# Bottleneck tail unit: new placement of the shared row's activations and projection weights, 64-by-64 tiling of the first pointwise matmuls, finer PSUM waits before the depthwise taps

A Trainium2 kernel in raw Bass, reviewed for correctness before it was run.

## The reference

~~~python
import numpy as np
import jax
import jax.numpy as jnp
def _softmax(x, axis=-1):
    return jax.nn.softmax(x, axis=axis)
def _gelu(x):
    return jax.nn.gelu(x, approximate=True)
def _silu(x):
    return jax.nn.silu(x)
def _sigmoid(x):
    return jax.nn.sigmoid(x)
def _layernorm(x, axis=-1, eps=1e-05):
    m = jnp.mean(x, axis=axis, keepdims=True)
    v = jnp.var(x, axis=axis, keepdims=True)
    return (x - m) / jnp.sqrt(v + eps)
def _scatter_add(tgt, idx, src, axis=0):
    return tgt.at[idx].add(src)
def _segment_sum(src, seg, n):
    return jax.ops.segment_sum(src, seg, n)
kernel_name = 'mk_conv_seq_d2_conv_nchw96_r2_7472c2'
def setup_inputs(seed: int=0):
    np.random.seed(seed)
    _w = jnp.asarray
    def _rec_inputs():
        import jax
        import jax.numpy as jnp
        _gk = jax.random.key(seed)
        x = -0.0001667 + 0.9999 * jax.random.normal(jax.random.fold_in(_gk, 1), (8, 48, 96, 96), jnp.float32)
        return x
    x = _rec_inputs()
    def _L0_conv_setup():
        import jax, jax.numpy as jnp
        import numpy as np
        from jax import lax
        B, C, H, W = (8, 48, 96, 96)
        HC = 48
        EPS = 1e-05
        def _convlstm_scan(x_rows, w_mid, b, reverse):
            hc = w_mid.shape[0] // 4
            dn = ('NCH', 'OIH', 'NCH')
            def step(carry, xr):
                h, c = carry
                inp = jnp.concatenate([xr, h], axis=1)
                gates = lax.conv_general_dilated(inp, w_mid, (1,), 'SAME', dimension_numbers=dn) + b[None, :, None]
                i, f, g, o = jnp.split(gates, 4, axis=1)
                c2 = jax.nn.sigmoid(f) * c + jax.nn.sigmoid(i) * jnp.tanh(g)
                h2 = jax.nn.sigmoid(o) * jnp.tanh(c2)
                return ((h2, c2), h2)
            z = jnp.zeros((x_rows.shape[1], hc, x_rows.shape[3]), x_rows.dtype)
            _, hs = lax.scan(step, (z, z), x_rows, reverse=reverse)
            return hs
        key = jax.random.key(seed)
        ks = jax.random.split(key, 6)
        s = 0.05
        x = jax.random.normal(ks[0], (B, C, H, W), jnp.float32)
        w_f = jax.random.normal(ks[1], (4 * HC, C + HC, 3, 3), jnp.float32) * s
        b_f = jnp.zeros((4 * HC,), jnp.float32)
        w_b = jax.random.normal(ks[2], (4 * HC, C + HC, 3, 3), jnp.float32) * s
        b_b = jnp.zeros((4 * HC,), jnp.float32)
        w_proj = jax.random.normal(ks[3], (C, 2 * HC), jnp.float32) * s
        gamma = jnp.ones((C,), jnp.float32)
        beta = jnp.zeros((C,), jnp.float32)
        return {'x': x, 'w_f': w_f, 'b_f': b_f, 'w_b': w_b, 'b_b': b_b, 'w_proj': w_proj, 'gamma': gamma, 'beta': beta}
    _L0_conv_all = _L0_conv_setup()
    _L0_conv_in = {k: v for k, v in _L0_conv_all.items() if k in ('w_f', 'b_f', 'w_b', 'b_b', 'w_proj', 'gamma', 'beta')}
    del _L0_conv_all
    def _L1_conv_setup():
        import jax, jax.numpy as jnp
        import numpy as np
        from jax import lax
        INP, HID, OUP = (48, 288, 48)
        BUDGET = 0.5
        EPS = 1e-05
        def _bn(x, g, b, m, v):
            scale = (g / jnp.sqrt(v + EPS))[None, :, None, None]
            return x * scale + (b - m * g / jnp.sqrt(v + EPS))[None, :, None, None]
        def _conv1x1(x, w):
            return jnp.einsum('oi,bihw->bohw', w, x)
        def _dwconv3x3(x, w):
            c = x.shape[1]
            return lax.conv_general_dilated(x, w, window_strides=(1, 1), padding='SAME', dimension_numbers=('NCHW', 'OIHW', 'NCHW'), feature_group_count=c)
        def _maxpool3x3(m):
            return lax.reduce_window(m, -jnp.inf, lax.max, (1, 1, 3, 3), (1, 1, 1, 1), 'SAME')
        key = jax.random.key(seed)
        ks = jax.random.split(key, 16)
        d = {}
        d['x'] = jax.random.normal(ks[0], (16, INP, 56, 56), jnp.float32)
        d['w_pw1'] = jax.random.normal(ks[1], (HID, INP), jnp.float32) * 0.1
        d['bn1_g'] = jax.random.uniform(ks[2], (HID,), jnp.float32)
        d['bn1_b'] = jax.random.normal(ks[3], (HID,), jnp.float32) * 0.1
        d['bn1_m'] = jax.random.normal(ks[4], (HID,), jnp.float32) * 0.1
        d['bn1_v'] = jax.random.uniform(ks[5], (HID,), jnp.float32) + 0.5
        d['w_dw'] = jax.random.normal(ks[6], (HID, 1, 3, 3), jnp.float32) * 0.2
        d['bnd_g'] = jax.random.uniform(ks[7], (HID,), jnp.float32)
        d['bnd_b'] = jax.random.normal(ks[8], (HID,), jnp.float32) * 0.1
        d['bnd_m'] = jax.random.normal(ks[9], (HID,), jnp.float32) * 0.1
        d['bnd_v'] = jax.random.uniform(ks[10], (HID,), jnp.float32) + 0.5
        d['w_pw2'] = jax.random.normal(ks[11], (OUP, HID), jnp.float32) * 0.05
        d['bn2_g'] = jax.random.uniform(ks[12], (OUP,), jnp.float32)
        d['bn2_b'] = jax.random.normal(ks[13], (OUP,), jnp.float32) * 0.1
        d['bn2_m'] = jax.random.normal(ks[14], (OUP,), jnp.float32) * 0.1
        d['bn2_v'] = jax.random.uniform(ks[15], (OUP,), jnp.float32) + 0.5
        k2 = jax.random.split(jax.random.fold_in(key, 1), 2)
        d['w_mask'] = jax.random.normal(k2[0], (1, INP), jnp.float32) * 0.3
        d['b_mask'] = jnp.zeros((1,), jnp.float32)
        d['w_sal'] = jax.random.normal(k2[1], (HID, INP), jnp.float32) * 0.3
        d['b_sal'] = jnp.zeros((HID,), jnp.float32)
        return d
    _L1_conv_all = _L1_conv_setup()
    _L1_conv_in = {k: v for k, v in _L1_conv_all.items() if k in ('w_pw1', 'bn1_g', 'bn1_b', 'bn1_m', 'bn1_v', 'w_dw', 'bnd_g', 'bnd_b', 'bnd_m', 'bnd_v', 'w_pw2', 'bn2_g', 'bn2_b', 'bn2_m', 'bn2_v', 'w_mask', 'b_mask', 'w_sal', 'b_sal')}
    del _L1_conv_all
    return {'x': x, 'L0_conv_w_f': _L0_conv_in['w_f'], 'L0_conv_b_f': _L0_conv_in['b_f'], 'L0_conv_w_b': _L0_conv_in['w_b'], 'L0_conv_b_b': _L0_conv_in['b_b'], 'L0_conv_w_proj': _L0_conv_in['w_proj'], 'L0_conv_gamma': _L0_conv_in['gamma'], 'L0_conv_beta': _L0_conv_in['beta'], 'L1_conv_w_pw1': _L1_conv_in['w_pw1'], 'L1_conv_bn1_g': _L1_conv_in['bn1_g'], 'L1_conv_bn1_b': _L1_conv_in['bn1_b'], 'L1_conv_bn1_m': _L1_conv_in['bn1_m'], 'L1_conv_bn1_v': _L1_conv_in['bn1_v'], 'L1_conv_w_dw': _L1_conv_in['w_dw'], 'L1_conv_bnd_g': _L1_conv_in['bnd_g'], 'L1_conv_bnd_b': _L1_conv_in['bnd_b'], 'L1_conv_bnd_m': _L1_conv_in['bnd_m'], 'L1_conv_bnd_v': _L1_conv_in['bnd_v'], 'L1_conv_w_pw2': _L1_conv_in['w_pw2'], 'L1_conv_bn2_g': _L1_conv_in['bn2_g'], 'L1_conv_bn2_b': _L1_conv_in['bn2_b'], 'L1_conv_bn2_m': _L1_conv_in['bn2_m'], 'L1_conv_bn2_v': _L1_conv_in['bn2_v'], 'L1_conv_w_mask': _L1_conv_in['w_mask'], 'L1_conv_b_mask': _L1_conv_in['b_mask'], 'L1_conv_w_sal': _L1_conv_in['w_sal'], 'L1_conv_b_sal': _L1_conv_in['b_sal']}
def reference(x, L0_conv_w_f, L0_conv_b_f, L0_conv_w_b, L0_conv_b_b, L0_conv_w_proj, L0_conv_gamma, L0_conv_beta, L1_conv_w_pw1, L1_conv_bn1_g, L1_conv_bn1_b, L1_conv_bn1_m, L1_conv_bn1_v, L1_conv_w_dw, L1_conv_bnd_g, L1_conv_bnd_b, L1_conv_bnd_m, L1_conv_bnd_v, L1_conv_w_pw2, L1_conv_bn2_g, L1_conv_bn2_b, L1_conv_bn2_m, L1_conv_bn2_v, L1_conv_w_mask, L1_conv_b_mask, L1_conv_w_sal, L1_conv_b_sal):
    import jax
    import jax.numpy as jnp
    def _L0_conv_ref(x, w_f, b_f, w_b, b_b, w_proj, gamma, beta):
        import jax, jax.numpy as jnp
        import numpy as np
        from jax import lax
        B, C, H, W = (8, 48, 96, 96)
        HC = 48
        EPS = 1e-05
        def _convlstm_scan(x_rows, w_mid, b, reverse):
            hc = w_mid.shape[0] // 4
            dn = ('NCH', 'OIH', 'NCH')
            def step(carry, xr):
                h, c = carry
                inp = jnp.concatenate([xr, h], axis=1)
                gates = lax.conv_general_dilated(inp, w_mid, (1,), 'SAME', dimension_numbers=dn) + b[None, :, None]
                i, f, g, o = jnp.split(gates, 4, axis=1)
                c2 = jax.nn.sigmoid(f) * c + jax.nn.sigmoid(i) * jnp.tanh(g)
                h2 = jax.nn.sigmoid(o) * jnp.tanh(c2)
                return ((h2, c2), h2)
            z = jnp.zeros((x_rows.shape[1], hc, x_rows.shape[3]), x_rows.dtype)
            _, hs = lax.scan(step, (z, z), x_rows, reverse=reverse)
            return hs
        xr = jnp.transpose(x, (2, 0, 1, 3))
        hs_f = _convlstm_scan(xr, w_f[:, :, 1, :], b_f, reverse=False)
        hs_b = _convlstm_scan(xr, w_b[:, :, 1, :], b_b, reverse=True)
        feats = jnp.concatenate([hs_f, hs_b], axis=2)
        feats = jnp.transpose(feats, (1, 2, 0, 3))
        y = jnp.einsum('oc,bchw->bohw', w_proj, feats)
        mu = jnp.mean(y, axis=(0, 2, 3))
        var = jnp.var(y, axis=(0, 2, 3))
        yn = (y - mu[None, :, None, None]) * lax.rsqrt(var + EPS)[None, :, None, None]
        y = gamma[None, :, None, None] * yn + beta[None, :, None, None]
        return jax.nn.relu(y) + x
    def _L1_conv_ref(x, w_pw1, bn1_g, bn1_b, bn1_m, bn1_v, w_dw, bnd_g, bnd_b, bnd_m, bnd_v, w_pw2, bn2_g, bn2_b, bn2_m, bn2_v, w_mask, b_mask, w_sal, b_sal):
        import jax, jax.numpy as jnp
        import numpy as np
        from jax import lax
        INP, HID, OUP = (48, 288, 48)
        BUDGET = 0.5
        EPS = 1e-05
        def _bn(x, g, b, m, v):
            scale = (g / jnp.sqrt(v + EPS))[None, :, None, None]
            return x * scale + (b - m * g / jnp.sqrt(v + EPS))[None, :, None, None]
        def _conv1x1(x, w):
            return jnp.einsum('oi,bihw->bohw', w, x)
        def _dwconv3x3(x, w):
            c = x.shape[1]
            return lax.conv_general_dilated(x, w, window_strides=(1, 1), padding='SAME', dimension_numbers=('NCHW', 'OIHW', 'NCHW'), feature_group_count=c)
        def _maxpool3x3(m):
            return lax.reduce_window(m, -jnp.inf, lax.max, (1, 1, 3, 3), (1, 1, 1, 1), 'SAME')
        logits = _conv1x1(x, w_mask) + b_mask[None, :, None, None]
        mask = (logits >= 0).astype(x.dtype)
        mask_dilate = _maxpool3x3(mask)
        pooled = jnp.mean(x, axis=(2, 3))
        s = jax.nn.sigmoid(pooled @ w_sal.T + b_sal)
        k = int(round(BUDGET * HID))
        thr = lax.top_k(s, k)[0][:, -1:]
        vector = (s >= thr).astype(x.dtype)
        h = jax.nn.relu(_bn(_conv1x1(x, w_pw1), bn1_g, bn1_b, bn1_m, bn1_v)) * mask_dilate
        h = h * vector[:, :, None, None]
        h = jax.nn.relu(_bn(_dwconv3x3(h, w_dw), bnd_g, bnd_b, bnd_m, bnd_v)) * mask
        h = h * vector[:, :, None, None]
        h = _bn(_conv1x1(h, w_pw2), bn2_g, bn2_b, bn2_m, bn2_v) * mask
        return x + h
    def _gn(v, G=32, eps=1e-05):
        B_, C_, H_, W_ = v.shape
        g = v.reshape(B_, G, C_ // G, H_, W_)
        m = jnp.mean(g, axis=(2, 3, 4), keepdims=True)
        s = jnp.var(g, axis=(2, 3, 4), keepdims=True)
        return ((g - m) / jnp.sqrt(s + eps)).reshape(v.shape)
    def _ln_c(v, eps=1e-06):
        m = jnp.mean(v, axis=1, keepdims=True)
        s = jnp.var(v, axis=1, keepdims=True)
        return (v - m) / jnp.sqrt(s + eps)
    def _ln_t(v, eps=1e-05):
        m = jnp.mean(v, axis=-1, keepdims=True)
        s = jnp.var(v, axis=-1, keepdims=True)
        return (v - m) / jnp.sqrt(s + eps)
    def _to_tokens(v):
        B_, C_, H_, W_ = v.shape
        return v.reshape(B_, C_, H_ * W_).transpose(0, 2, 1)
    def _from_tokens(t, like):
        B_, C_, H_, W_ = like.shape
        return t.transpose(0, 2, 1).reshape(B_, C_, H_, W_)
    x = _L0_conv_ref(x, L0_conv_w_f, L0_conv_b_f, L0_conv_w_b, L0_conv_b_b, L0_conv_w_proj, L0_conv_gamma, L0_conv_beta)
    x = _L1_conv_ref(x, L1_conv_w_pw1, L1_conv_bn1_g, L1_conv_bn1_b, L1_conv_bn1_m, L1_conv_bn1_v, L1_conv_w_dw, L1_conv_bnd_g, L1_conv_bnd_b, L1_conv_bnd_m, L1_conv_bnd_v, L1_conv_w_pw2, L1_conv_bn2_g, L1_conv_bn2_b, L1_conv_bn2_m, L1_conv_bn2_v, L1_conv_w_mask, L1_conv_b_mask, L1_conv_w_sal, L1_conv_b_sal)
    return x
_drawn_inputs = setup_inputs
def setup_inputs(seed=0):
    import zlib
    import numpy as np
    out = dict(_drawn_inputs(seed))
    spreads = {'L0_conv_b_f': (0.0, 0.1),
     'L0_conv_b_b': (0.0, 0.1),
     'L0_conv_gamma': (1.0, 0.2),
     'L0_conv_beta': (0.0, 0.1),
     'L1_conv_b_sal': (0.0, 0.8)}
    factors = {'L1_conv_w_pw1': 3.386,
     'L1_conv_bn1_g': 3.775,
     'L1_conv_bn1_b': 8.0,
     'L1_conv_bn1_m': 8.0,
     'L1_conv_bn1_v': 8.0,
     'L1_conv_bnd_g': 4.882,
     'L1_conv_bnd_b': 3.637,
     'L1_conv_bnd_m': 6.275,
     'L1_conv_bnd_v': 8.0,
     'L1_conv_bn2_g': 2.881,
     'L1_conv_bn2_v': 8.0,
     'L1_conv_w_sal': 3.112}
    for name, (base, spread) in spreads.items():
        noise = np.random.default_rng([zlib.crc32(name.encode()), seed]).standard_normal(out[name].shape)
        drawn = base * np.exp(spread * noise) if base else spread * noise
        out[name] = jnp.asarray(drawn.astype(out[name].dtype))
    for name, factor in factors.items():
        out[name] = (out[name] * factor).astype(out[name].dtype)
    return out
~~~

## The kernel before

This version passed the check below.

Parts that the change does not touch are left out, as marked.

~~~python
from contextlib import ExitStack
import numpy as np
import concourse.bass as bass
from concourse import mybir
F32 = mybir.dt.float32
F32R = mybir.dt.float32r
I32 = mybir.dt.int32
BF16 = mybir.dt.bfloat16
ACT = mybir.ActivationFunctionType
ALU = mybir.AluOpType
AX = mybir.AxisListType
B, C, H, W = 8, 48, 96, 96
HB = B // 2
HC = 48
HID = 288
P = 128
LO, HI = 0, 64
PX = H * W
NH = HB * W
WP = W + 2
HG = 96
NG = HID // HG
TOPK = 144
EPS = 1e-5
S1, T1, TAP, SD, TD, W2, NPAR = 0, 1, 2, 11, 12, 13, 64
UNITS = 3
UC = 64
CH = 8
CPX = CH * W
NCH = H // CH
X1_PART = 16 * W
X_PARTS = HB * PX // X1_PART
KEPT = 7
KEPT_PX = 2 * B * W
HEAD = 64
IN_TAIL = (H - HEAD) * HB * W // KEPT_PX
CONSTS = 3 * P + HG + 2 * UNITS * UC
ROW_B = B
P_IMAGES = (0, 4, 1, 5, 2, 6)
D_UNITS = (ROW_B, 3, 7)
D_IMAGES = D_UNITS[1:]
GROUPS = (0, 1, 3, 2)
W_A = 0
W_B = W_A + HB * P
W_DG = W_B + HB * 32
W_P2 = W_DG + len(P_IMAGES) * 9 * 32
FOLDED = 2 + 64
W_D2 = W_P2 + len(P_IMAGES) * 2 * FOLDED
W_B2 = W_D2 + len(D_IMAGES) * 64
W_PRM = W_B2 + 2 * P
W_PRB = W_PRM + 13 * (B + 1)
W_ZT = W_PRB + 4
WCOLS = W_ZT + 1
H1_PX = (CH + 2) * WP
SHARED = max((2 * KEPT - IN_TAIL) * KEPT_PX, WCOLS + 5 * H1_PX + CPX)
def carved(shared, at, *shape):
    size = 1
    for n in shape:
        size *= n
# ... lines 60 to 64 left out
    return flat.rearrange("p (n a b c) -> p n a b c", n=shape[0], a=shape[1], b=shape[2])
def y_rows(y, lanes, pair, lo, hi):
    head, tail = y
    runs = []
# ... lines 69 to 73 left out
    return [(at, ap, ap.shape[1] * W) for at, ap in runs]
def y_flat(y, lanes, pair, at, count):
    head, tail = y
    part, base = (head, 0) if at < HEAD * W else (tail, HEAD * W)
# ... lines 78 to 80 left out
def kept_place(pair):
    return pair if pair < KEPT else pair - H // 2 + 2 * KEPT
def at_least(eng, sem, value):
    if not isinstance(value, int) or value > 0:
        eng.wait_ge(sem, value)
def recurrence(nc, x_steps, w_gates, w_kinds, h_rows, x_lanes, x_parts, x_copied, h_kept, w_proj, wp, wp_loaded):
    STEPS = H
    SETS = 8
    FULL = B * WP
    XC = 16
    XR = C - XC
    KEEP = 40.0
    with ExitStack() as ctx:
        def sb(name, shape, dt=F32):
            return ctx.enter_context(nc.sbuf_tensor(name, shape, dt))
        def sem(name):
            return ctx.enter_context(nc.semaphore(name))
# ... lines 98 to 113 left out
        gates = [[ctx.enter_context(nc.psum_tensor(f"gates{p}{d}", [P, 2, 512], F32)) for d in range(2)] for p in range(2)]
# ... lines 115 to 141 left out
        def load_weights(eng, d):
            def src(row, lanes_by, count, tap, taps):
                a = w_gates[row:row + 1, 1 + tap, 2 * d:2 * d + 2, :]
                return bass.AP(tensor=a.tensor, offset=a.offset, ap=[[lanes_by * 28 * P, count]] + taps + [[1, 2 * P]])
# ... lines 146 to 150 left out
            for n in range(2):
                eng.dma_start(w_raw[base + n:base + 32:2, 3:6], src(even, 2, 16, 0, each)).then_inc(w_loaded[d], 16)
                eng.dma_start(w_raw[base + 32 + n:base + 64:2, 3:6], src(last, 1, 16, 0, each)).then_inc(w_loaded[d], 16)
            both = [[4 * P, 2]]
            eng.dma_start(w_raw[base:base + 32, 6], src(even, 2, 16, 0, both)).then_inc(w_loaded[d], 16)
            eng.dma_start(w_raw[base + 32:base + 64, 6], src(last, 1, 16, 0, both)).then_inc(w_loaded[d], 16)
            eng.dma_start(w_raw[base:base + 16, 7], src(even, 2, 16, 2, [])).then_inc(w_loaded[d], 16)
            eng.dma_start(w_raw[base + 16:base + 32, 7], src(last, 1, 16, 2, [])).then_inc(w_loaded[d], 16)
            eng.dma_start(w_raw[base + 32:base + 34, 7], w_gates[96:98, 0, 2 * d:2 * d + 2, :]).then_inc(w_loaded[d], 16)
        @block.sync
        def _(sp):
# ... lines 162 to 178 left out
            def store_h(i, e):
                for d in range(2):
# ... lines 181 to 185 left out
                    else:
                        to = h_rows[two, own, row]
                    sp.dma_start(to, h_new[e][own]).then_inc(h_stored[e], 16)
            load_raw(0, 0)
            sp.wait_ge(dve_clear, 1)
            a = w_kinds[0:1, 1, 0:1]
            ones = bass.AP(tensor=a.tensor, offset=a.offset, ap=[[4, HI], [1, 1]])
            sp.dma_start(minus[1:P:2], ones, allow_slow_non_contiguous=True).then_inc(minus_loaded, 16)
            for d in range(2):
                sp.dma_start(h_new[1][HI * d + HC:HI * d + HI], x_steps[0, HI * d:HI * d + XC]).then_inc(first_in, 16)
# ... lines 196 to 198 left out
            for e in range(2):
# ... lines 200 to 204 left out
                load_raw(2 + e, e)
            def body(i, first=False, raw=True, last=False):
                for e in range(2):
                    t = 2 * i + e
# ... lines 209 to 419 left out
def projection(nc, h_rows, h_kept, wp, wp_loaded, y, stats):
    ROWS, BUFS, BANKS = 2, 4, 8
    HERE = 2 * KEPT
    LOADED = range(KEPT, H // 2 - KEPT)
    ORDER = [("kept", 0), ("kept", 1)]
# ... lines 425 to 429 left out
    USE = {pair: n for n, pair in enumerate(LOADED)}
    AT = {pair: n for n, (kind, pair) in enumerate(ORDER) if kind == "loaded"}
    with ExitStack() as ctx:
        def sem(name):
            return ctx.enter_context(nc.semaphore(name))
        h_in = [ctx.enter_context(nc.sbuf_tensor(f"h_in{n}", [P, ROWS, B, W], F32)) for n in range(BUFS)]
        ps = ctx.enter_context(nc.psum_tensor("proj", [P, BANKS, 512], F32))
# ... lines 437 to 453 left out
        def _(pe):
            pe.wait_ge(wp_loaded, 16)
            for k in range(H):
# ... lines 457 to 464 left out
                for half in range(2):
                    mm = nc.tensor.matmul(ps[64 * half:64 * half + 64, k % BANKS, 0:NH], wp[:],
                                          h[:, k % ROWS, HB * half:HB * half + HB, :],
                                          start=True, stop=True)
                mm.then_inc(row_summed, 1)
        @block.scalar
        def _(act):
# ... lines 472 to 481 left out
def residual(nc, shared, y, stats, consts, norms, x_parts, x_copied, sums, folded, prefetch, w_mask, b_mask, mask_rows, masks_stored,
             cst, ws, bs, par, loaded, place, passes, ident32, half_of):
    PART = X1_PART
    PARTS = X_PARTS
    BUFS = 6
    BLOCK = 512
    BLOCKS = PX // BLOCK
    with ExitStack() as ctx:
        def sb(name, shape, dt=F32):
            return ctx.enter_context(nc.sbuf_tensor(name, shape, dt))
        def sem(name):
            return ctx.enter_context(nc.semaphore(name))
# ... lines 494 to 505 left out
        logits = ctx.enter_context(nc.psum_tensor("logits", [P, 2, BLOCK], F32))
# ... lines 507 to 520 left out
        ps_s = ctx.enter_context(nc.psum_tensor("ps_s", [P, NG, B], F32))
        ps_b = [ctx.enter_context(nc.psum_tensor(f"ps_b{n}", [P, 512], F32)) for n in range(2)]
        ps_p = ctx.enter_context(nc.psum_tensor("ps_p", [P, NG, B], F32))
        ps_z = ctx.enter_context(nc.psum_tensor("ps_z", [P, C], F32))
        ps_t = ctx.enter_context(nc.psum_tensor("ps_t", [P, B], F32))
# ... lines 526 to 537 left out
        def _(sp):
# ... lines 539 to 544 left out
            for half in range(2):
                lanes = slice(64 * half, 64 * half + 64)
                sp.dma_start(w_one[lanes, 31:32], w_mask[lanes, 64 * half:64 * half + 1],
                             allow_slow_non_contiguous=True).then_inc(mask_loaded, 16)
            sp.dma_start(limit[:, 0:1], b_mask).then_inc(mask_loaded, 16)
            for i in range(2, PARTS):
# ... lines 551 to 559 left out
        def _(dve):
            count = [0]
            def then(ins):
                count[0] += 1
                ins.then_inc(step, 1)
                dve.wait_ge(step, count[0])
            then(nc.vector.bn_aggr(half_stat[:], stats[:]))
            then(nc.vector.tensor_copy(moments[:, 0:1], half_stat[:, 0:1]))
# ... lines 568 to 574 left out
            nc.vector.tensor_scalar(ratio[:, 0:1], half_stat[:, 0:1], half_stat[:, 0:1], -1.0, ALU.mult,
                                    ALU.mult).then_inc(side_step, 1)
            dve.wait_ge(side_step, 2)
            then(nc.vector.tensor_tensor(nv[:, 0, 7:8], ratio[:, 0:1], half_stat[:, 1:2], ALU.add))
# ... lines 579 to 585 left out
            then(nc.vector.tensor_tensor(folded[:, 0, :], ratio[:], nv[:, 1, :], ALU.mult))
            nc.vector.tensor_tensor(tmp[:], folded[:, 0, :], nv[:, 3, :], ALU.mult).then_inc(side_step, 1)
            dve.wait_ge(side_step, 3)
            then(nc.vector.tensor_tensor(folded[:, 1, :], nv[:, 2, :], tmp[:], ALU.subtract))
            dve.wait_ge(mask_loaded, 48)
            nc.vector.tensor_scalar(limit[:, 1:2], limit[:, 0:1], -1.0, None, ALU.mult).then_inc(limit_ready, 1)
            for i in range(PARTS):
                dve.wait_ge(relued, i + 1)
# ... lines 594 to 597 left out
            dve.wait_ge(added, PARTS)
            nc.vector.tensor_reduce(sums[:], part_sums[:].rearrange("p (n b) -> p b n", b=HB), AX.X, ALU.add).then_inc(sums_ready, 1)
            def do(ins, wait=True):
                d[0] += 1
                ins.then_inc(dve_did, 1)
                if wait:
                    dve.wait_ge(dve_did, d[0])
            dve.wait_ge(loaded, 80)
            nc.vector.tensor_scalar(scales[:], ident[0:C, 0:C], folded[0:C, 0, 6:7], None, ALU.mult).then_inc(scales_ready, 1)
            for g in range(NG):
                do(nc.vector.tensor_copy(par[:, g, S1:T1 + 1], folded[0:HG, :, g]), False)
# ... lines 609 to 616 left out
                                               ALU.is_gt, ALU.add, accum_out=above[:, g, b:b + 1]), False)
                marks["counted", b] = d[0]
            dve.wait_ge(dve_did, d[0])
            do(nc.vector.tensor_scalar(chosen[:], above[:], float(TOPK), None, ALU.is_lt))
            marks["chosen"] = d[0]
            dve.wait_ge(limit_ready, 1)
            dve.wait_ge(logits_done, 1)
            nc.vector.tensor_scalar(masks, logits[:], limit[:, 1:2], None, ALU.is_ge).then_inc(masks_ready, 1)
            nc.vector.tensor_reduce(ident32[:], ident.rearrange("p (k c) -> p c k", k=4), AX.X, ALU.add)
            nc.vector.tensor_reduce(half_of[:], ident.rearrange("p (i h k) -> p h i k", i=HB, h=2), AX.XY, ALU.add)
            dve.wait_ge(pe_did, marks_pe("places", 0))
            do(nc.vector.scalar_tensor_tensor(place[:], ps_p[0:HG], 1.0, chosen[:], ALU.add, ALU.mult))
            do(nc.vector.tensor_scalar(place[:], place[:], -1.0, None, ALU.add))
            do(nc.vector.tensor_reduce(most[:], ps_t[0:HG], AX.X, ALU.max))
            dve.wait_ge(scales_spread, 1)
            for g in range(NG):
                nc.vector.tensor_tensor(par[:, g, W2:W2 + C], par[:, g, W2:W2 + C], ps_z[0:HG], ALU.mult).then_inc(w2_scaled, 1)
            dve.wait_ge(w2_scaled, NG)
            do(nc.vector.tensor_scalar(passes[0:1, 0:1], most[0:1], float(TOPK), 1.0, ALU.is_gt, ALU.add))
        @block.scalar
        def _(act):
# ... lines 638 to 640 left out
            for i in range(PARTS):
                at = own(i)
                nc.scalar.activation(at, at, ACT.Relu, bias=folded[:, 1, 7:8],
                                     scale=folded[:, 0, 7:8]).then_inc(relued, 1)
            act.wait_ge(pe_did, 1)
            for g in range(NG):
                nc.scalar.activation(sal[:, g, :], ps_s[0:HG, g, :], ACT.Sigmoid, bias=bs[:, g:g + 1],
                                     scale=1.0 / PX).then_inc(act_did, 1)
            act.wait_ge(act_did, NG)
            for b in range(B):
# ... lines 651 to 656 left out
        def _(pe):
            pe.wait_ge(pairing_loaded, 16)
            pe.wait_ge(step, 3)
            nc.tensor.matmul(ps, pairing[:], moments[:], start=True, stop=True).then_inc(averaged, 1)
            pe.wait_ge(mask_loaded, 48)
            def block_of(j, pairs):
# ... lines 663 to 668 left out
                if j == BLOCKS - 1 and pairs[-1] == HB - 1:
                    mm.then_inc(logits_done, 1)
            for j in range(BLOCKS - 3):
                if j % 3 == 0:
# ... lines 673 to 675 left out
            for j in range(BLOCKS - 3, BLOCKS):
                block_of(j, (0, 1))
            def did(mm, name):
                mm.then_inc(pe_did, 1)
                t[0] += 1
                assert t[0] == marks_pe(*name), name
# ... lines 682 to 689 left out
            pe.wait_ge(scales_ready, 1)
            nc.tensor.matmul(ps_z[0:HG, :], ones[0:C, 0:HG], scales[:], start=True, stop=True).then_inc(scales_spread, 1)
            for b in range(B):
                pe.wait_ge(spread_ready, b + 1)
# ... lines 694 to 719 left out
def gather(nc, shared, cst, par, w1, place, folded, packs, packs_stored, passes, ident32, half_of):
    ORDER = [pair + HB * half for pair in range(HB) for half in range(2)]
    FOLD = C + 2
    with ExitStack() as ctx:
        def sb(name, shape, dt=F32):
            return ctx.enter_context(nc.sbuf_tensor(name, shape, dt))
        def sem(name):
            return ctx.enter_context(nc.semaphore(name))
# ... lines 728 to 731 left out
        ps_w = [ctx.enter_context(nc.psum_tensor(f"ps_w{n}", [P, 512], F32)) for n in range(2)]
        ps_q = [ctx.enter_context(nc.psum_tensor(f"ps_q{n}", [P, 512], F32)) for n in range(2)]
        ps_tail = ctx.enter_context(nc.psum_tensor("ps_tail", [P, 512], F32))
# ... lines 735 to 739 left out
        ODD = len(P_IMAGES) // 2
        def odd_before(n):
            return min(max(n, 0) // 2, ODD)
        def tile(q):
            return spare if q else wt
        def repeated(ap, count):
            return bass.AP(tensor=ap.tensor, offset=ap.offset, ap=[ap.ap[0], [0, count]] + list(ap.ap[1:]))
        @block.sync
# ... lines 748 to 758 left out
        def _(pool):
            def program(q):
                nc.gpsimd.memset(tile(q)[:, W_B:W_B + HB * 32], 0.0)
                nc.gpsimd.memset(tile(q)[:, W_P2:W_PRM], 0.0).then_inc(cleared, 1)
            program(0)
            n = pool.value_load(passes[0:1, 0:1], min_val=1, max_val=2)
# ... lines 765 to 767 left out
        def _(pe):
            def program(q):
                for k, b in enumerate(ORDER):
                    pair, half = b % HB, b // HB
                    if half == 0:
                        pe.wait_ge(onehot_ready, (B + 1) * q + k + 2)
                        at_least(pe, w1_copied, HB * q + pair - 1)
                        for g in range(NG):
                            for h in range(2):
                                mm = nc.tensor.matmul(ps_w[pair % 2][64 * h:64 * h + 64, 0:TOPK], w1[:, g, :],
                                                      onehot[:, g, pair + HB * h, :], start=(g == 0), stop=(g == NG - 1),
                                                      skip_group_check=True)
                        mm.then_inc(w1_gathered, 1)
                    at_least(pe, params_ready, B * q + k - 1)
                    at_least(pe, copied_out, (B - ODD) * q + max(k - 1, 0) - odd_before(k - 1))
                    at_least(pe, folds_copied, ODD * q + odd_before(k - 1))
                    for g in range(NG):
                        for m in range(2):
                            mm = nc.tensor.matmul(ps_q[k % 2][64 * m:64 * m + 64, 0:NPAR], onehot[:, g, b, 64 * m:64 * m + 64],
                                                  par[:, g, :], start=(g == 0), stop=(g == NG - 1), skip_group_check=True)
                    mm.then_inc(gathered, 1)
                at_least(pe, last_copied, q)
                pe.wait_ge(onehot_ready, (B + 1) * (q + 1))
                for turn in range(2):
                    for g in range(NG):
                        for i in range(HB):
                            lane = 32 * ((i + 2 * turn) % HB)
                            mm = nc.tensor.matmul(ps_tail[lane:lane + 32, NPAR * turn:NPAR * (turn + 1)],
                                                  onehot_b[:, g, i, :, :], par[:, g, :],
                                                  start=(g == 0), stop=(g == NG - 1), skip_group_check=True)
                mm.then_inc(tail_gathered, 1)
            n = pe.value_load(passes[0:1, 0:1], min_val=1, max_val=2)
            program(0)
# ... lines 801 to 803 left out
        def _(act):
            def program(q):
                act.wait_ge(cleared, q + 1)
                for pair in range(HB):
# ... lines 808 to 810 left out
                    for half in range(2):
                        own, to = slice(64 * half, 64 * half + 64), W_B + 32 * pair + 16 * half
                        last = nc.scalar.activation(tile(q)[own, to:to + 16], got[own, P:TOPK], ACT.Copy)
                    last.then_inc(w1_copied, 1)
                    if pair < ODD:
                        k = 2 * pair + 1
# ... lines 817 to 829 left out
        def _(dve):
            def program(q):
# ... lines 832 to 847 left out
                for k, b in enumerate(ORDER):
                    dve.wait_ge(gathered, B * q + k + 1)
                    got = ps_q[k % 2]
                    nc.vector.tensor_copy(w[:, W_PRM + 13 * b:W_PRM + 13 * b + 13], got[:, 0:W2]).then_inc(params_ready, 1)
                    if b in P_IMAGES:
                        u = P_IMAGES.index(b)
# ... lines 854 to 864 left out
                        to = W_DG + 32 * 9 * u
                        nc.vector.tensor_tensor(w[:, to:to + 32 * 9].rearrange("p (t k) -> p t k", t=9),
                                                repeated(ident32[:], 9), taps, ALU.mult).then_inc(diagonal, 1)
                    else:
                        u = D_IMAGES.index(b)
                        nc.vector.tensor_copy(w[:, W_D2 + 64 * u:W_D2 + 64 * u + C], got[:, W2:W2 + C]).then_inc(copied_out, 1)
                dve.wait_ge(tail_gathered, q + 1)
                nc.vector.tensor_copy(w[:, W_PRM + 13 * B:W_PRM + 13 * B + 13], ps_tail[:, 0:W2])
                for turn in range(2):
                    for half in range(2):
                        to = W_B2 + P * turn + 64 * half
                        nc.vector.tensor_scalar(w[:, to:to + C], ps_tail[:, NPAR * turn + W2:NPAR * turn + W2 + C],
                                                half_of[:, half:half + 1], None, ALU.mult)
                for x in range(2):
                    for h in range(2):
                        own = slice(64 * h, 64 * h + 64)
                        turn = x ^ h
                        nc.vector.tensor_copy(w[own, W_PRB + 2 * x:W_PRB + 2 * x + 2],
                                              ps_tail[own, NPAR * turn + SD:NPAR * turn + TD + 1])
                if q == 0:
                    nc.vector.tensor_copy(w[:, W_ZT:W_ZT + 1], folded[:, 1, 6:7]).then_inc(last_copied, 1)
                else:
# ... lines 887 to 891 left out
def bottleneck(nc, shared, y, out_lanes, packs, passes, mask_rows, masks_stored):
    NP, ND, NZ = len(P_IMAGES) // 2, len(D_UNITS), len(GROUPS)
    JOBS = 9
    with ExitStack() as ctx:
        def sb(name, shape, dt=F32):
            return ctx.enter_context(nc.sbuf_tensor(name, shape, dt))
        def sem(name):
            return ctx.enter_context(nc.semaphore(name))
# ... lines 900 to 909 left out
        ps1 = ctx.enter_context(nc.psum_tensor("ps1", [P, 2, 512], F32))
        psd = ctx.enter_context(nc.psum_tensor("psd", [P, 4, 512], F32))
        ps2 = ctx.enter_context(nc.psum_tensor("ps2", [P, 2, 512], F32))
# ... lines 913 to 920 left out
        pw2_done, zm_done = sem("pw2_done"), sem("zm_done")
        def par(unit, col):
            return wt[:, W_PRM + 13 * unit + col:W_PRM + 13 * unit + col + 1]
        def rows(ap):
            return ap.rearrange("p (m r w) -> p m r w", m=2, w=W)
        def window(h1, tap):
            dy, dx = divmod(tap, 3)
            return h1[:, dy:dy + CH, dx:dx + W].rearrange("p (m r) w -> p m r w", m=2)
# ... lines 929 to 932 left out
        FIRST_PAIR, SECOND_PAIR, DVE_PAIR, THIRD_PAIR = 0, 1, 3, 2
        AT = {SECOND_PAIR: 0, DVE_PAIR: 2, THIRD_PAIR: 4, FIRST_PAIR: 6}
# ... lines 935 to 940 left out
        ALL_JOBS = JOBS * NCH
        LATE = group(NCH - 1, NZ - 2)
        LAST = group(NCH - 1, NZ - 1)
        def bank_of(j, n):
            return (ps1[:, n], psd[:, n], psd[:, 2 + n])[j if j < 3 else 0]
        def sums_of(n):
            return ps1 if n == LAST else ps2
        ALL_D, ALL_P, ALL_Z = ND * NCH, NP * NCH, NZ * NCH
# ... lines 949 to 961 left out
        def _(sp):
# ... lines 963 to 981 left out
            with sp.If(npass > 1):
                sp.wait_ge(out_added, 16 * (ALL_Z - 1))
                sp.wait_ge(late_added, 16)
                sp.dma_start(wt[:], packs).then_inc(w_in, 16)
                masks(1)
                sp.wait_ge(w_in, 32)
        @block.tensor
        def _(pe):
            def one_pass(o):
                J, D, PU, Z = ALL_JOBS * o, ALL_D * o, ALL_P * o, ALL_Z * o
                def begin(j, bank):
                    if j not in (1, 2):
                        at_least(pe, relu1_done, 2 * (J + j) + bank)
                def pw1(c, pair, r):
                    j = job(c, pair, r)
                    lo, hi, _ = span(c, r)
                    for half in range(2):
                        own = slice(64 * half, 64 * half + 64)
                        begin(j, half)
                        for at, x1, count in y_rows(y, own, pair, lo, hi):
                            mm = nc.tensor.matmul(bank_of(j, half)[:, at:at + count], wt[own, W_A + P * pair:W_A + P * (pair + 1)],
                                                  x1, start=True, stop=True)
                    mm.then_inc(pw1_done, 1)
                def pw1_b(c):
                    for r in range(2):
                        lo, hi, _ = span(c, r)
                        begin(job_b(c), r)
                        for pair in range(HB):
                            for at, x1, count in y_rows(y, slice(0, P), pair, lo, hi):
                                mm = nc.tensor.matmul(bank_of(job_b(c), r)[32 * pair:32 * pair + 32, at:at + count],
                                                      wt[:, W_B + 32 * pair:W_B + 32 * (pair + 1)],
                                                      x1, start=True, stop=True)
                    mm.then_inc(pw1_done, 1)
                def taps(c, k, these):
                    s = NP * c + k
                    if these[0] == 0:
                        pe.wait_ge(relu1_done, 2 * (J + (job(c, k, 1) if s else job_b(0))) + 3)
                        pe.wait_ge(relu2p_done, 2 * (PU + s) + 1)
                    for tap in these:
                        dy, dx = divmod(tap, 3)
                        for m in range(2):
                            for x in range(2):
                                to = W_DG + 32 * (9 * (2 * k + x) + tap)
                                for i in range(2):
                                    for b in range(2):
                                        own = slice(64 * i + 32 * b, 64 * i + 32 * b + 32)
                                        lane = 64 * m + 32 * (b ^ x)
                                        mm = nc.tensor.matmul(psd[lane:lane + 32, 2 * x + i, 0:NH], wt[own, to:to + 32],
                                                              h1p[2 * (s % 2) + x][own, dy + 4 * m:dy + 4 * m + 4, dx:dx + W],
                                                              start=(tap == 0), stop=(tap == 8), skip_group_check=True)
                    if these[-1] == 8:
                        mm.then_inc(taps_done, 1)
                def pw2(c, g):
                    n, pair = group(c, g), GROUPS[g]
# ... lines 1036 to 1040 left out
                    if pair < NP:
                        s = NP * c + pair
                        pe.wait_ge(relu2p_done, 2 * (PU + s) + 3)
                        for i in range(2):
                            for half in range(2):
                                for m in range(2):
                                    own = slice(64 * m, 64 * m + 64)
                                    to = W_P2 + FOLDED * (2 * (2 * pair + half) + i) + 2
                                    mm = nc.tensor.matmul(to_sums[64 * half:64 * half + 64, m, 0:NH], wt[own, to:to + 64],
                                                          h2p[(2 * s + half) % 3][own, i, :], start=(i == 0), stop=False,
                                                          skip_group_check=True)
                        mm.then_inc(h2p_read, 1)
                    else:
                        pe.wait_ge(relu2_done, D + ND * c + D_UNITS.index(pair + HB) + 2)
                        for m in range(2):
                            for half in range(2):
                                d = D_UNITS.index(pair + HB * half)
                                to = W_D2 + 64 * D_IMAGES.index(pair + HB * half)
                                nc.tensor.matmul(to_sums[64 * half:64 * half + 64, m, 0:NH], wt[:, to:to + 64],
                                                 acc[d][:, m * NH:(m + 1) * NH], start=True, stop=False,
                                                 skip_group_check=True)
                    if pair < NP:
                        pe.wait_ge(relu2_done, D + ND * c + 2)
                    for m in range(2):
                        lane = 32 * ((pair + 2 * m) % HB)
                        mm = nc.tensor.matmul(to_sums[:, m, 0:NH], wt[lane:lane + 32, W_B2 + P * m:W_B2 + P * (m + 1)],
                                              h2b[lane:lane + 32, m, :], start=False, stop=True, skip_group_check=True)
                    mm.then_inc(pw2_done, 1)
                pe.wait_ge(w_in, 16 * o + 16)
                pw1(0, FIRST_PAIR, 0)
                pw1(0, FIRST_PAIR, 1)
                pw1_b(0)
                for c in range(NCH):
                    pw1(c, SECOND_PAIR, 0)
                    if c:
                        pw2(c - 1, 1)
# ... lines 1077 to 1111 left out
        def _(act):
# ... lines 1113 to 1117 left out
            def one_pass(o):
                J, D, PU, Z = ALL_JOBS * o, ALL_D * o, ALL_P * o, ALL_Z * o
# ... lines 1120 to 1125 left out
                def free(b, c):
                    if b in P_IMAGES:
                        act.wait_ge(taps_done, PU + max(pair_of(b, c) - 1, 0) + 1)
                    else:
                        d = ND * c + D_UNITS.index(b)
# ... lines 1131 to 1139 left out
                def relu1(c, pair, r):
                    j = job(c, pair, r)
                    act.wait_ge(pw1_done, J + j + 2)
                    for half in range(2):
                        b = pair + HB * half
                        if r == 0:
                            free(b, c)
                        keep(b, c, r, bank_of(j, half)).then_inc(relu1_done, 1)
                def relu1_b(c):
                    act.wait_ge(pw1_done, J + job_b(c) + 2)
                    free(ROW_B, c)
                    for r in range(2):
                        keep(ROW_B, c, r, bank_of(job_b(c), r)).then_inc(relu1_done, 1)
                def product(c, s, j):
                    d = ND * c + s
# ... lines 1155 to 1159 left out
                    nc.scalar.activation(rows(acc[s][:]), window(h1d[d % 2], 0), ACT.Copy,
                                         scale=par(D_UNITS[s], TAP)).then_inc(prod_done, 1)
                def relu2(c, s):
                    d = ND * c + s
                    act.wait_ge(acc_done, D + d + 2)
                    a = acc[s]
                    if s:
                        b = D_UNITS[s]
                        nc.scalar.activation(a[:], a[:], ACT.Relu, bias=par(b, TD), scale=par(b, SD)).then_inc(relu2_done, 1)
                        return
                    if c:
                        act.wait_ge(pw2_done, Z + group(c - 1, 3) + 2)
                    nc.scalar.activation(h2b[:, 0, :], a[:, 0:NH], ACT.Relu, bias=par(ROW_B, TD), scale=par(ROW_B, SD))
                    for x in range(2):
                        own, to = slice(64 * x, 64 * x + 64), slice(64 * (1 - x), 64 * (1 - x) + 64)
                        col = W_PRB + 2 * x
                        last = nc.scalar.activation(h2b[to, 1, :], a[own, NH:2 * NH], ACT.Relu, bias=wt[own, col + 1:col + 2],
                                                    scale=wt[own, col:col + 1])
                    last.then_inc(relu2_done, 1)
                def relu2p(c, k, x):
                    s = NP * c + k
                    if x == 0:
                        act.wait_ge(taps_done, PU + s + 2)
                    at_least(act, h2p_read, PU + s - 1 + x)
                    for i in range(2):
                        col = W_P2 + FOLDED * (2 * (2 * k + x) + i)
                        last = nc.scalar.activation(h2p[(2 * s + x) % 3][:, i, :], psd[:, 2 * x + i, 0:NH], ACT.Relu,
                                                    bias=wt[:, col + 1:col + 2], scale=wt[:, col:col + 1])
                    last.then_inc(relu2p_done, 1)
                act.wait_ge(w_in, 16 * o + 16)
                relu1(0, FIRST_PAIR, 0)
# ... lines 1191 to 1226 left out
        def _(dve):
            dve.sem_inc(acc_done, 1)
            dve.sem_inc(zm_done, 1)
            def one_pass(o):
                D, Z = ALL_D * o, ALL_Z * o
                TAPS = 8
                def add_taps(c, s, these):
# ... lines 1234 to 1236 left out
                    for tap in these:
                        if tap > 1:
                            dve.wait_ge(chain, (TAPS - 1) * (D + d) + tap - 1)
                        a = rows(acc[s][:])
                        nc.vector.scalar_tensor_tensor(a, window(h1d[d % 2], tap), par(D_UNITS[s], TAP + tap), a, ALU.mult,
                                                       ALU.add).then_inc(acc_done if tap == TAPS else chain, 1)
                def masked(c, g):
                    n = group(c, g)
# ... lines 1245 to 1249 left out
                    nc.vector.scalar_tensor_tensor(zm, sums_of(n)[:, :, 0:NH], wt[:, W_ZT:W_ZT + 1], m, ALU.add,
                                                   ALU.mult).then_inc(zm_done, 1)
                FIRST, SECOND = (1, 2, 3, 4), (5, 6, 7, 8)
                dve.wait_ge(w_in, 16 * o + 16)
# ... lines 1254 to 1271 left out
        def _(pool):
# ... lines 1273 to 1277 left out
            def one_pass(o):
                Z = ALL_Z * o
                for n in range(ALL_Z):
# ... lines 1281 to 1286 left out
                    pool.dma_start(out_lanes[:, at:at + CPX], (z_late if late else z)[0:HI + C],
                                   accum_op=ALU.add).then_inc(late_added if late else out_added, 16)
                pool.wait_ge(out_added, 16 * (ALL_Z - 1) * (o + 1))
                pool.wait_ge(late_added, 16 * (o + 1))
            over_passes(pool, one_pass)
def build(nc, x_steps, x_lanes, w_gates, w_kinds, w_proj, norms, consts, w_sal, b_sal, hid, w_pw1, w_mask, b_mask, out):
    h_rows = nc.dram_tensor("h_rows", [H // 2, P, 2, B, W], F32).ap()
    packs = nc.dram_tensor("packs", [P, WCOLS], F32).ap()
    mask_rows = nc.dram_tensor("mask_rows", [2, HB, PX], BF16).ap()
    x_parts = nc.dram_tensor("x_parts", [X_PARTS, P, X1_PART], F32).ap()
    with ExitStack() as ctx:
        def sb(name, shape, dt=F32):
            return ctx.enter_context(nc.sbuf_tensor(name, shape, dt))
        x_copied, wp_loaded = (ctx.enter_context(nc.semaphore(name)) for name in ("x_copied", "wp_loaded"))
# ... lines 1301 to 1313 left out
        packs_stored = ctx.enter_context(nc.semaphore("packs_stored"))
        masks_stored = ctx.enter_context(nc.semaphore("masks_stored"))
        y_head = sb("y_head", [P, HB, HEAD, W])
        y = (y_head, y_tail)
        with ExitStack() as own:
            stats = own.enter_context(nc.sbuf_tensor("stats", [P, 6 * H], F32))
            projection(nc, h_rows, h_kept, wp, wp_loaded, y, stats)
            cst = own.enter_context(nc.sbuf_tensor("cst", [P, CONSTS], F32))
            par = own.enter_context(nc.sbuf_tensor("par", [HG, NG, NPAR], F32))
            w1 = own.enter_context(nc.sbuf_tensor("w1", [HG, NG, 64], F32))
            place = own.enter_context(nc.sbuf_tensor("place", [HG, NG, B], F32))
            ident32 = own.enter_context(nc.sbuf_tensor("ident32", [P, 32], F32))
            half_of = own.enter_context(nc.sbuf_tensor("half_of", [P, 2], F32))
            ws = own.enter_context(nc.sbuf_tensor("ws", [P, 2, NG, HG], F32))
            bs = own.enter_context(nc.sbuf_tensor("bs", [HG, NG], F32))
            loaded = own.enter_context(nc.semaphore("selection_loaded"))
            def prefetch(sp):
                for to, src in ((cst, consts), (ws, w_sal), (bs, b_sal), (par, hid), (w1, w_pw1)):
                    sp.dma_start(to[:], src).then_inc(loaded, 16)
            residual(nc, shared, y, stats, consts, norms, x_parts, x_copied, sums, folded, prefetch, w_mask, b_mask, mask_rows,
                     masks_stored, cst, ws, bs, par, loaded, place, passes, ident32, half_of)
            gather(nc, shared, cst, par, w1, place, folded, packs, packs_stored, passes, ident32, half_of)
        bottleneck(nc, shared, y, out, packs, passes, mask_rows, masks_stored)
def kernel(x, L0_conv_w_f, L0_conv_b_f, L0_conv_w_b, L0_conv_b_b, L0_conv_w_proj, L0_conv_gamma, L0_conv_beta,
# ... lines 1338 to 1425 left out
    args = [nc.dram_tensor(name, a.shape, mybir.dt.from_np(a.dtype), kind="ExternalInput").ap() for name, a in ins.items()]
    args.append(nc.dram_tensor("out", (HI + C, HB * PX), F32, kind="ExternalOutput").ap())
# ... lines 1428 to 1432 left out
~~~

## The change

The shared tail unit, which carries the last 16 kept channels of all eight images, is laid out so that its second pointwise matmuls use 64-row by 64-column tiles. For this, `h2b` holds one slot per group of two pairs, with each pixel half on its own 64 lanes, and `half_of` and `W_B2` grow to eight weight slots packed 48 columns apart. The first pointwise matmul is split into two 64-column parts. The depthwise taps wait for the two PSUM bank pairs separately, so they can start while the other pair is still being evacuated.

~~~diff
--- before.py
+++ after.py
@@ -46,9 +46,9 @@
 W_P2 = W_DG + len(P_IMAGES) * 9 * 32
 FOLDED = 2 + 64
 W_D2 = W_P2 + len(P_IMAGES) * 2 * FOLDED
 W_B2 = W_D2 + len(D_IMAGES) * 64
-W_PRM = W_B2 + 2 * P
+W_PRM = W_B2 + 8 * C + 16
 W_PRB = W_PRM + 13 * (B + 1)
 W_ZT = W_PRB + 4
 WCOLS = W_ZT + 1
 H1_PX = (CH + 2) * WP
@@ -622,9 +622,9 @@
             dve.wait_ge(limit_ready, 1)
             dve.wait_ge(logits_done, 1)
             nc.vector.tensor_scalar(masks, logits[:], limit[:, 1:2], None, ALU.is_ge).then_inc(masks_ready, 1)
             nc.vector.tensor_reduce(ident32[:], ident.rearrange("p (k c) -> p c k", k=4), AX.X, ALU.add)
-            nc.vector.tensor_reduce(half_of[:], ident.rearrange("p (i h k) -> p h i k", i=HB, h=2), AX.XY, ALU.add)
+            nc.vector.tensor_reduce(half_of[:], ident.rearrange("p (a g k) -> p g a k", a=2, g=4), AX.XY, ALU.add)
             dve.wait_ge(pe_did, marks_pe("places", 0))
             do(nc.vector.scalar_tensor_tensor(place[:], ps_p[0:HG], 1.0, chosen[:], ALU.add, ALU.mult))
             do(nc.vector.tensor_scalar(place[:], place[:], -1.0, None, ALU.add))
             do(nc.vector.tensor_reduce(most[:], ps_t[0:HG], AX.X, ALU.max))
@@ -870,12 +870,12 @@
                         nc.vector.tensor_copy(w[:, W_D2 + 64 * u:W_D2 + 64 * u + C], got[:, W2:W2 + C]).then_inc(copied_out, 1)
                 dve.wait_ge(tail_gathered, q + 1)
                 nc.vector.tensor_copy(w[:, W_PRM + 13 * B:W_PRM + 13 * B + 13], ps_tail[:, 0:W2])
                 for turn in range(2):
-                    for half in range(2):
-                        to = W_B2 + P * turn + 64 * half
+                    for g in range(4):
+                        to = W_B2 + C * (4 * turn + g)
                         nc.vector.tensor_scalar(w[:, to:to + C], ps_tail[:, NPAR * turn + W2:NPAR * turn + W2 + C],
-                                                half_of[:, half:half + 1], None, ALU.mult)
+                                                half_of[:, g:g + 1], None, ALU.mult)
                 for x in range(2):
                     for h in range(2):
                         own = slice(64 * h, 64 * h + 64)
                         turn = x ^ h
@@ -997,11 +997,13 @@
                     lo, hi, _ = span(c, r)
                     for half in range(2):
                         own = slice(64 * half, 64 * half + 64)
                         begin(j, half)
-                        for at, x1, count in y_rows(y, own, pair, lo, hi):
-                            mm = nc.tensor.matmul(bank_of(j, half)[:, at:at + count], wt[own, W_A + P * pair:W_A + P * (pair + 1)],
-                                                  x1, start=True, stop=True)
+                        for part in range(2):
+                            to, col = slice(64 * part, 64 * part + 64), W_A + P * pair + 64 * part
+                            for at, x1, count in y_rows(y, own, pair, lo, hi):
+                                mm = nc.tensor.matmul(bank_of(j, half)[to, at:at + count], wt[own, col:col + 64],
+                                                      x1, start=True, stop=True, skip_group_check=True)
                     mm.then_inc(pw1_done, 1)
                 def pw1_b(c):
                     for r in range(2):
                         lo, hi, _ = span(c, r)
@@ -1015,13 +1017,14 @@
                 def taps(c, k, these):
                     s = NP * c + k
                     if these[0] == 0:
                         pe.wait_ge(relu1_done, 2 * (J + (job(c, k, 1) if s else job_b(0))) + 3)
-                        pe.wait_ge(relu2p_done, 2 * (PU + s) + 1)
                     for tap in these:
                         dy, dx = divmod(tap, 3)
-                        for m in range(2):
-                            for x in range(2):
+                        for x in range(2):
+                            if tap == 0:
+                                at_least(pe, relu2p_done, 2 * (PU + s) + x)
+                            for m in range(2):
                                 to = W_DG + 32 * (9 * (2 * k + x) + tap)
                                 for i in range(2):
                                     for b in range(2):
                                         own = slice(64 * i + 32 * b, 64 * i + 32 * b + 32)
@@ -1060,12 +1063,13 @@
                                                  acc[d][:, m * NH:(m + 1) * NH], start=True, stop=False,
                                                  skip_group_check=True)
                     if pair < NP:
                         pe.wait_ge(relu2_done, D + ND * c + 2)
-                    for m in range(2):
-                        lane = 32 * ((pair + 2 * m) % HB)
-                        mm = nc.tensor.matmul(to_sums[:, m, 0:NH], wt[lane:lane + 32, W_B2 + P * m:W_B2 + P * (m + 1)],
-                                              h2b[lane:lane + 32, m, :], start=False, stop=True, skip_group_check=True)
+                    for half in range(2):
+                        for m in range(2):
+                            own, to = slice(64 * m, 64 * m + 64), W_B2 + C * (4 * (m ^ (pair // 2)) + 2 * (pair % 2) + half)
+                            mm = nc.tensor.matmul(to_sums[64 * half:64 * half + 64, m, 0:NH], wt[own, to:to + 64],
+                                                  h2b[own, pair // 2, :], start=False, stop=True, skip_group_check=True)
                     mm.then_inc(pw2_done, 1)
                 pe.wait_ge(w_in, 16 * o + 16)
                 pw1(0, FIRST_PAIR, 0)
                 pw1(0, FIRST_PAIR, 1)
@@ -1168,13 +1172,15 @@
                         nc.scalar.activation(a[:], a[:], ACT.Relu, bias=par(b, TD), scale=par(b, SD)).then_inc(relu2_done, 1)
                         return
                     if c:
                         act.wait_ge(pw2_done, Z + group(c - 1, 3) + 2)
-                    nc.scalar.activation(h2b[:, 0, :], a[:, 0:NH], ACT.Relu, bias=par(ROW_B, TD), scale=par(ROW_B, SD))
                     for x in range(2):
                         own, to = slice(64 * x, 64 * x + 64), slice(64 * (1 - x), 64 * (1 - x) + 64)
+                        stays, moves = slice(NH * x, NH * x + NH), slice(NH * (1 - x), NH * (1 - x) + NH)
                         col = W_PRB + 2 * x
-                        last = nc.scalar.activation(h2b[to, 1, :], a[own, NH:2 * NH], ACT.Relu, bias=wt[own, col + 1:col + 2],
+                        nc.scalar.activation(h2b[own, x, :], a[own, stays], ACT.Relu, bias=par(ROW_B, TD)[own],
+                                             scale=par(ROW_B, SD)[own])
+                        last = nc.scalar.activation(h2b[to, x, :], a[own, moves], ACT.Relu, bias=wt[own, col + 1:col + 2],
                                                     scale=wt[own, col:col + 1])
                     last.then_inc(relu2_done, 1)
                 def relu2p(c, k, x):
                     s = NP * c + k
@@ -1322,9 +1328,9 @@
             par = own.enter_context(nc.sbuf_tensor("par", [HG, NG, NPAR], F32))
             w1 = own.enter_context(nc.sbuf_tensor("w1", [HG, NG, 64], F32))
             place = own.enter_context(nc.sbuf_tensor("place", [HG, NG, B], F32))
             ident32 = own.enter_context(nc.sbuf_tensor("ident32", [P, 32], F32))
-            half_of = own.enter_context(nc.sbuf_tensor("half_of", [P, 2], F32))
+            half_of = own.enter_context(nc.sbuf_tensor("half_of", [P, 4], F32))
             ws = own.enter_context(nc.sbuf_tensor("ws", [P, 2, NG, HG], F32))
             bs = own.enter_context(nc.sbuf_tensor("bs", [HG, NG], F32))
             loaded = own.enter_context(nc.semaphore("selection_loaded"))
             def prefetch(sp):
~~~

## The check

The check is the build for the chip, then a run in the instruction-level simulator with its race detector on. The run must end, and the outputs must be finite and agree with the reference within bounds. The ways it can end:

A. it passes
B. a data race: two accesses to the same memory (SBUF, PSUM or DRAM) that nothing orders, a PSUM bank conflict among them
C. a semaphore race: a wait that different increments can meet, or an increment or clear that is not ordered with a wait and can change what the wait sees
D. deadlock or hang: instructions wait on each other for ever, whether the build finds the cycle, the simulator stops, or the run times out
E. NaN or inf turns up in an output or on the way
F. wrong values: finite, but they differ from the reference by more than the check allows
G. a read of memory that was never written or still holds another tile's data, or an access out of bounds
H. the build refuses the kernel: no space, an operand or instruction that the hardware rules do not allow, or a check of the builder such as low-precision accumulation
I. the chip stops the program with an error

## The review, before the run

**Tail weights.** A tail lane is 32·pair + 16·half + k. `ident.rearrange("p (a g k) -> p g a k", a=2, g=4)` has k = 16. It therefore marks `(p % 64)//16 == g`, which is g = 2·(pair%2) + half. In `ps_tail`, turn 0 holds pair i at block i, and turn 1 holds it two blocks away. Slot (turn, g) on lanes 64·m thus serves pair 2·(m^turn) + g//2, half g%2. The matmul picks turn `m ^ (pair // 2)` and g `2 * (pair % 2) + half`, which gives back exactly `pair` and `half`. The other 48 lanes have zero weight against finite data.

**`h2b`.** The read `h2b[own, pair // 2, :]` needs pair group x in slot x, with pixel half m on lanes 64·m.
- `stays` writes lanes 64x, slot x, pixel half x.
- `moves` writes lanes 64(1-x), slot x, pixel half 1-x.
- The four writes cover the tile.
- Bias and scale are read on the input's lanes. For own = 64x, the `W_PRB` column pair x was filled with turn 0, so both calls use the right pairs' parameters.
- Only the last ACT instruction increments `relu2_done`, as before. Reuse is still held by `pw2_done, Z + group(c - 1, 3) + 2`.

**Overlapping slots.** Slots are 48 apart but read 64 wide. The last read ends at 7·48 + 64 = 400 = `8 * C + 16`. The final 16 columns are zeroed by `memset(tile(q)[:, W_P2:W_PRM], 0.0)`, whose end moves with `W_PRM`. Spilled columns give finite values in output lanes 48–63 and 112–127. Those are padding: lanes 112–127 are never stored, and 48–63 hold no channel.

**Tap waits.** `relu2p_done` must start at 1, because the old first wait was for 1 and `pw2` waits for 2s+3.
- Wait 2s means `relu2p(s-1, 0)` is done, which frees banks 0 and 1.
- Wait 2s+1 means `relu2p(s-1, 1)` is done, which frees banks 2 and 3.
- ACT reads `psd[:, 2 * x + i, 0:NH]` and PE writes `2 * x + i`, so each wait covers its own banks.
- At s = 0, the `relu1_done` wait covers jobs 1 and 2, which borrowed `psd`. A second pass is gated by `w_in`.
- The waits are weaker or equal and come no earlier than before, so no new cycle arises.

**PSUM groups.** In `pw2`, row tile m always writes bank m, in the P path and in the new tail matmuls. Two row tiles therefore never meet in one bank. The PSUM page of the Trainium skill makes the zero region bank × written quadrants. Each (half, m) region gets its start=True first and only accumulates afterwards. Swapping x and m in the taps leaves one row tile per bank and quadrant within a tap.

**`pw1`.** Both column parts of one half use the same row tile and bank on disjoint partitions, and each matmul is a complete group. The increment sits on the last matmul of half 1, part 1, so `pw1_done` counts are unchanged. K=64, M=64 operands are already used by `pw2`.

**Space.** This deserves the least trust, since some allocations are not shown. `WCOLS` goes from 3666 to 3810, and `SHARED` from 9334 to 9478 columns, which is 576 bytes more per partition. The SBUF page of the Trainium skill leaves about 208 KiB usable.
- Projection: 98304 + 49152 + 37912 + 24576 + 2304 = 212248. That leaves about 600 bytes for `wp` (about 256) and a few small tiles.
- Bottleneck: `y` plus shared take 185368. The `h2p` tiles outside shared, `acc`, `h2b` and `z` take about 21.5 KB, and a sixth h1 tile and a mask buffer about 5.4 KB. This also fits narrowly if the late output tile is carved from storage already counted.
- Eight full 64-column slots would add 1024 bytes, which by the same sums would be too much. The 48-column packing looks sized to the limit.
- Two tiles of `WCOLS` still fit in `shared` (7620 of 9478).

**Numerics.** The products and sums are the same, with extra zero terms.

Chances: A 82%, B 3%, C 1%, D 1%, E 1%, F 4%, G 1%, H 6%, I 1%.

Forecast: A

## The result

The version passed the check. It also gave the right result on a Trainium2 chip.

## Which parts matter

Each of these was run through the same check:

- the change without its part at lines 874 to 1003 (from `for half in range(2):`) of the kernel before: gave wrong values ("output 0 (8, 48, 96, 96): relative error 4.844e-02 (under 2e-2 is asked for); farthest at (7, 5, 53, 2): 0.5702739953994751 for -0.36778053641319275")
- the change without its part at lines 1019 to 1023 (from `pe.wait_ge(relu2p_done, 2 * (PU + s) + 1)`) of the kernel before: passed the check
- the change without its part at lines 1064 to 1067 (from `for m in range(2):`) of the kernel before: gave wrong values ("output 0 (8, 48, 96, 96): relative error 5.231e-02 (under 2e-2 is asked for); farthest at (4, 45, 46, 62): 1.987902283668518 for 0.883506178855896")

## Why

The change moves the tail unit to a new layout, and the two halves of that layout have to agree. The writer of the weights sits in the `gather` stage and the reader in `pw2`. `relu2` places the activations between them.

**Weight slots.** `half_of` now marks `(p % 64)//16 == g`. In `ps_tail`, turn t puts pair (block + 2t) % 4 on a 32-lane block. Slot (t, g) on lanes 64·m therefore carries pair 2·(m^t) + g//2, half g%2. The matmul picks its slot with `W_B2 + C * (4 * (m ^ (pair // 2)) + 2 * (pair % 2) + half)`, so t = m ^ (pair//2), which gives back exactly `pair` and `half`.

Two runs bear on this agreement:
- Leaving out the part that spans the slot writes and the `pw1` split gave 4.844e-02.
- Leaving out the new tail matmul gave 5.231e-02.

In each run, writes and reads followed different layouts. The data stayed finite, so the failure was wrong values. The first run does not separate its two pieces. By the code, unsplit `pw1` matmuls compute the same products, so the slot writes account for the error (not run alone).

**Activations.** `h2b[own, x, :]` takes pixel half x from `stays`. `h2b[to, x, :]` takes half 1-x from `moves` and lands on lanes 64(1-x). Slot G on lanes 64·m thus holds pair group G at pixel half m, which is what `h2b[own, pair // 2, :]` reads. Swapping `stays` and `moves` would mix the pixel halves (not run). The last of these four ACT calls carries their only `relu2_done` increment, and reuse is still held by `pw2_done, Z + group(c - 1, 3) + 2`.

**Overlapping slots.** Slots are 48 columns apart and read 64 wide, so the extra columns feed output lanes 48–63 and 112–127 only. The store is `z_late if late else z)[0:HI + C]`, which stops at lane 111. Lanes 48–63 are stored, in rows of `out` that hold no channel, since channels fill 48 of each 64 lanes; the code that takes the channels out of `out` is not printed. The last read ends at column 400 = `8 * C + 16`, still inside `memset(tile(q)[:, W_P2:W_PRM], 0.0)`. `WCOLS` grew by 144, or 576 bytes per partition, and the build found room.

**Tap waits.** The old first wait asked for 1 at s = 0, so the semaphore must start at 1. Wait 2s then means `relu2p(s-1, 0)` has finished reading banks 0 and 1. Wait 2s + 1 does the same for banks 2 and 3. PE writes `psd[lane:lane + 32, 2 * x + i, 0:NH]`, so each wait covers just the banks about to be overwritten. One count lower on the x = 0 wait could let PE write banks that ACT still reads (not run). Leaving this part out passed, as expected, because the old single wait is the stronger one. The finer waits only allow an earlier start.

**PSUM groups.** In the P path and in the tail, row tile m writes only bank m. Every 64-lane region gets its `start` matmul before the accumulating one.

**Not settled.** No timing is shown, so any gain is unknown. The `relu2` and `pw1` parts were not run on their own. Even a mismatched tail moved the error only to about 5e-2 against a limit of 2e-2, so a slip touching a few images might stay under the limit (not run).

## On a chip

The PSUM page of the Trainium skill says that TensorE writes from different row tiles of one tiling mode into one bank and quadrant at the same time raise an error or give silently wrong sums on hardware; whether the simulator models this is not shown. In this code the P path and the tail keep row tile m to bank m, and this version also gave the right result on a Trainium2 chip.

## The review in hindsight

The forecast was right. The deciding step was the slot algebra: "Slot (turn, g) on lanes 64·m thus serves pair 2·(m^turn) + g//2, half g%2", checked against the matmul's index and against the lanes `relu2` writes. The two failing runs show that this agreement carries the result. The count of `relu2p_done` at 2s and 2s+1 was also correct.

One step leaves a case out: "Two row tiles therefore never meet in one bank". It looked only at the P path and the tail. For pair 3 the `else` branch first issues matmuls over all 128 rows, `wt[:, to:to + 64]`, into the same banks, and the tail's 64-row matmuls follow. That case was not discussed, and the measurement cited under On a chip is for row tiles of one tiling mode, so it does not settle it. It did no harm here.

The space sums were rough because some allocations are not visible, and 6% for H was a fair price. The review did not ask how far a wrong tail would move the error.

## What to carry to other kernels

When a packed layout changes, write the owner of each slot and lane as a formula on the writing side, substitute the reader's index into it, and check that it gives back the same unit; changing only one side gave finite but wrong values here. When one wait is split into two finer ones, list the banks that each increment frees and the banks that the next writes touch. When slots overlap or are read wider than their pitch, follow the extra columns to the output lanes and see whether anything stores or reads them.
